# A change to a kernel

A Trainium2 kernel in raw Bass. Each change is traced through the code before it is run; then its result is given, and at the end why.

## The inputs

From the reference program:

~~~python
kernel_name = 'mk_flamingo_gated_d4_seqx_r8_9ae807'
~~~

The reference program's inputs, by name, type and shape:

~~~text
x: float32 [64, 64, 128]
ctx_768: float32 [64, 64, 96]
mask_BxS_bf1: bool [64, 64]
mask_BxS2_bf1: bool [64, 64]
g_xattn: float32 [4]
g_ffn: float32 [4]
L0_xattn_Wq: float32 [128, 1024]
L0_xattn_Wk: float32 [96, 1024]
L0_xattn_Wv: float32 [96, 1024]
L0_xattn_Wo: float32 [1024, 128]
L0_xattn_bo: float32 [128]
L0_ffn_Wg: float32 [128, 8]
L0_ffn_bg: float32 [8]
L0_ffn_W1: float32 [8, 128, 128]
L0_ffn_b1: float32 [8, 128]
L0_ffn_W2: float32 [8, 128, 128]
L0_ffn_b2: float32 [8, 128]
L1_xattn_Wq: float32 [128, 128]
L1_xattn_Wk: float32 [96, 128]
L1_xattn_Wv: float32 [96, 128]
L1_xattn_W_film_in: float32 [128, 256]
L1_xattn_b_film_in: float32 [256]
L1_xattn_W_film_out: float32 [128, 256]
L1_xattn_b_film_out: float32 [256]
L1_xattn_g_norm_in: float32 [128]
L1_xattn_b_norm_in: float32 [128]
L1_xattn_g_norm_out: float32 [128]
L1_xattn_b_norm_out: float32 [128]
L1_xattn_g_ffn: float32 [128]
L1_xattn_b_ffn: float32 [128]
L1_xattn_W1: float32 [128, 512]
L1_xattn_b1: float32 [512]
L1_xattn_W2: float32 [512, 128]
L1_xattn_b2: float32 [128]
L1_xattn_log_dt: float32 [128]
L1_xattn_A_re: float32 [128, 64]
L1_xattn_A_im: float32 [128, 64]
L1_xattn_C_re: float32 [128, 64]
L1_xattn_C_im: float32 [128, 64]
L1_xattn_D_skip: float32 [128]
L1_xattn_mod_gate: float32 []
L1_ffn_W1: float32 [128, 512]
L1_ffn_b1: float32 [512]
L1_ffn_W2: float32 [512, 128]
L1_ffn_b2: float32 [128]
L1_ffn_ln_gamma: float32 [128]
L1_ffn_ln_beta: float32 [128]
L1_ffn_Wr: float32 [128, 8]
L1_ffn_br: float32 [8]
L2_xattn_Wq: float32 [128, 512]
L2_xattn_Wk: float32 [96, 512]
L2_xattn_Wv: float32 [96, 512]
L2_xattn_Wout: float32 [512, 128]
L2_xattn_bout: float32 [128]
L2_ffn_w_gate: float32 [512, 128]
L2_ffn_w_up: float32 [512, 128]
L2_ffn_w_down: float32 [128, 512]
L3_xattn_Wq: float32 [128, 512]
L3_xattn_Wk: float32 [96, 512]
L3_xattn_Wv: float32 [96, 512]
L3_xattn_Wo: float32 [512, 128]
L3_xattn_bo: float32 [128]
L3_ffn_fast_b: float32 [16, 16]
L3_ffn_w_fc: float32 [512, 128]
L3_ffn_w_proj: float32 [128, 512]
L3_ffn_u: float32 [512, 16]
L3_ffn_v: float32 [16, 128]
L3_ffn_gate: float32 []
~~~

## The kernel

This version passes the check below. Parts that the changes do not touch are left out, as marked.

~~~python
from contextlib import ExitStack
import concourse.bass as bass
from concourse import mybir
ALU = mybir.AluOpType
ACT = mybir.ActivationFunctionType
AX = mybir.AxisListType
F32 = mybir.dt.float32
BF16 = mybir.dt.bfloat16
I32 = mybir.dt.int32
U8 = mybir.dt.uint8
P = 128
B, SEQ, D = 64, 64, 128
CTX, DC = 64, 96
TOK = B * SEQ
TILES = TOK // P
# ... lines 16 to 18 left out
EPS = 1e-5
EPSQ = 1e-5
# ... lines 21 to 27 stand in the diff
    def __init__(self, new):
        self.new, self.spare, self.used = new, [], [[]]
    def next_sublayer(self):
        if len(self.used) > 1:
            self.spare += self.used[-2]
        self.used.append([])
    def take(self, name, total=None):
        sem, base = self.spare.pop(0) if total and self.spare else (self.new(name), 0)
        if total:
            self.used[-1].append((sem, base + total))
        return Signal(sem, base, total)
# ... lines 39 to 51 left out
def allocate(nc, ctx):
    k = Parts()
    k.nc = nc
    k.sb = lambda name, shape, dt=F32: ctx.enter_context(nc.sbuf_tensor(name, shape, dt))
    k.semaphores = Semaphores(lambda name: ctx.enter_context(nc.semaphore(name)))
    k.sem = k.semaphores.take
    k.ps = ctx.enter_context(nc.psum_tensor("ps", [P, 8, BANK], F32))
# ... lines 59 to 63 left out
    k.gates = k.sb("gates", [P, 8])
    k.toep = k.sb("toeplitz", [P, D, SEQ])
    k.arena = k.sb("arena", [P, 30720])
# ... lines 67 to 73 left out
    k.xnT = k.sb("xnT", [P, 2, GT * P])
    return k
# ... lines 76 to 120 stand in the diff
        nc.gpsimd.memset(k.onesq[:], 1.0).then_inc(zero.sem, 1)
        e.wait_ge(zero.sem, zero.at(2))
# ... lines 123 to 126 left out
        nc.gpsimd.memset(k.ctxT[DC:P, :], 0.0).then_inc(zero.sem, 1)
        e.wait_ge(zero.sem, zero.at(5))
        nc.gpsimd.memset(k.ctxT[DC:DC + 1, :], 1.0).then_inc(zero.sem, 1)
# ... lines 130 to 135 stand in the diff
        for n in range(TILES // 4):
            e.wait_ge(laid.sem, laid.at(n - 7))
            for j in range(4):
                last = nc.tensor.transpose(k.ps[0:DC, n % 8, j * P:(j + 1) * P], ctx_tok[:, 4 * n + j, :], k.ident[:])
            last.then_inc(turned.sem, 1)
    def dve(e):
        k.ssm.dve_start(e)
        for n in range(TILES // 4):
            e.wait_ge(turned.sem, turned.at(n + 1))
            nc.vector.tensor_copy(k.ctxT[0:DC, n * BANK:(n + 1) * BANK], k.ps[0:DC, n % 8, :]).then_inc(laid.sem, 1)
    def act(e):
# ... lines 147 to 161 stand in the diff
    INNER = heads * DH
    NG = heads // 4
# ... lines 164 to 170 stand in the diff
    s_full, s_max, s_sub, s_exp = sem("scores"), sem("max"), sem("shifted"), sem("exp")
    s_sum, s_rec, s_prob = sem("sum"), sem("recip"), sem("probs")
    p_full, p_laid = sem("probsT_full"), sem("probsT_laid")
# ... lines 174 to 180 stand in the diff
    bo_row = cv.f32(D)
    w_T = cv.f32(3, C, P)
    mT = cv.f32(heads, D)
    mT_pair = mT.rearrange("p (c m) d -> p c m d", m=2)
    wvo = cv.f32(2, C, D)
    G = cv.f32(2, heads, P)
    VW = cv.f32(2, 2, C, D)
    PR = cv.f32(2, heads, CTX)
    PT = cv.f32(2, C, P)
    cg = cv.f32(2, P)
    mx = cv.f32(2, heads)
    sm = cv.f32(2, heads)
    rc = cv.f32(2, heads)
    ps = k.ps
    before = k.x_ready
# ... lines 196 to 208 stand in the diff
            if n % 4 == 0:
                e.wait_ge(w_laid.sem, w_laid.at(n // 4 - 3))
            if which == 0:
                last = nc.tensor.transpose(ps[:, n // 4 % 4, (n % 4) * P:(n % 4 + 1) * P], w_qk[:, 0, c * P:(c + 1) * P], k.ident[:])
            else:
                src = w_qk[0:DC, 1, c * P:(c + 1) * P] if which == 1 else w_v[0:DC, c * P:(c + 1) * P]
                last = nc.tensor.transpose(ps[:, n // 4 % 4, (n % 4) * P:(n % 4) * P + DC], src, k.ident[0:DC, 0:DC])
            if n % 4 == 3:
                last.then_inc(w_turned.sem, 1)
        e.wait_ge(w_laid.sem, w_laid.at(pairs // 4))
        for q in range(heads // 4):
            fold_v, q0 = divmod(q, C // 4)
            e.wait_ge(w_made.sem, w_made.at(2 * q - 2))
            for j in range(4):
                for m in range(2):
                    c, rows = 4 * q0 + j, slice(64 * m, 64 * m + 64)
                    last = nc.tensor.matmul(ps[0:DC, 4 + (2 * q + m) % 4, j * P:(j + 1) * P],
# ... lines 226 to 257 stand in the diff
    def ln_aggr(e, t, s):
        nc.vector.bn_aggr(k.mv[:, s, 0, :], k.stat[:, s, 0, :]).then_inc(mv_done.sem, 1)
# ... lines 260 to 270 left out
    def g_product(e, t, s, n):
# ... lines 272 to 274 left out
        for j in range(4):
            last = nc.tensor.matmul(ps[:, n % 2, j * P:(j + 1) * P], mT[:, 4 * n + j, :], cg[:, s, :], start=True, stop=True)
# ... lines 277 to 280 left out
    def v_product(e, t, s, b):
        if SB == 2:
            laid, count = (v1_laid, t) if b == 0 else (v0_laid, t + 1)
        else:
            laid, count = (v0_laid, t) if b == 0 else (v1_laid, t)
        e.wait_ge(laid.sem, laid.at(count))
        for n in range(C * D // BANK):
# ... lines 288 to 292 left out
    def pe_y(e, t, s):
# ... lines 294 to 298 left out
        for c in range(C):
            for b in range(2):
                last = nc.tensor.matmul(ps[64 * b:64 * b + 64, 2, 0:D], PT[:, s, c, 64 * b:64 * b + 64], VW[:, s, b, c, :],
                                        start=(c == 0), stop=(c == C - 1))
        last.then_inc(y_full.sem, 1)
    def pe_step(e, t, s):
# ... lines 305 to 327 left out
        if rounds:
            e.wait_ge(rounds.read.sem, rounds.read.at(t))
        if more(t, 1):
            e.wait_ge(xt_laid.sem, xt_laid.at(t + 2))
        for c in range(C):
# ... lines 333 to 339 stand in the diff
        xn_turn(e, 0, 0)
        pipelined_tiles(e, lambda t, s: pe_step(e, t, s))
        pe_y(e, TILES - 1, 1)
    def g_copy(e, t, s, n):
        e.wait_ge(g_full.sem, g_full.at(NG * t + n + 1))
        nc.scalar.copy(G[:, s, 4 * n:4 * n + 4, :], ps[:, n % 2, :].rearrange("p (h j) -> p h j", h=4)).then_inc(g_laid.sem, 1)
    def xn_copy(e, t, s):
        e.wait_ge(xt_full.sem, xt_full.at(t + 1))
        nc.scalar.copy(k.xnT[:, s, 0:P], ps[:, 3, 0:P]).then_inc(xt_laid.sem, 1)
    def act_step(e, t, s):
        o = 1 - s
        e.wait_ge(s_sub.sem, s_sub.at(t + 1))
        nc.scalar.activation(PR[:, s, :, :], PR[:, s, :, :], ACT.Exp, scale=SCALE).then_inc(s_exp.sem, 1)
# ... lines 353 to 356 left out
        src = ps[:, 6:8, :] if SB == 2 else ps[:, 7, :]
# ... lines 358 to 360 left out
        nc.scalar.copy(dst, src).then_inc(v1_laid.sem, 1)
# ... lines 362 to 367 left out
        if SB == 2:
            nc.scalar.copy(dst.rearrange("p (n w) -> p n w", n=2), ps[:, 2:4, :]).then_inc(p_laid.sem, 1)
# ... lines 370 to 375 stand in the diff
        pipelined_tiles(e, lambda t, s: act_step(e, t, s))
# ... lines 377 to 379 left out
    def dve_step(e, t, s):
        S = ps[:, 4:4 + SB, :].rearrange("p n (h j) -> p (n h) j", j=CTX)
# ... lines 382 to 386 left out
        nc.vector.tensor_tensor(PR[:, s, :, :], S, mx[:, s, :].unsqueeze(2).to_broadcast([P, heads, CTX]), ALU.subtract).then_inc(s_sub.sem, 1)
# ... lines 388 to 390 left out
        src = ps[:, 6:8, :] if SB == 2 else ps[:, 6, :]
# ... lines 392 to 394 left out
        nc.vector.tensor_copy(dst, src).then_inc(v0_laid.sem, 1)
# ... lines 396 to 402 left out
            dve_add(e, t - 1)
# ... lines 404 to 412 stand in the diff
        for t in range(2):
# ... lines 414 to 420 left out
    def pool_step(e, t, s):
# ... lines 422 to 424 left out
        nc.gpsimd.tensor_tensor(PR[:, s, :, :], PR[:, s, :, :], rc[:, s, :].unsqueeze(2).to_broadcast([P, heads, CTX]),
# ... lines 426 to 429 left out
        if ssm:
            ssm.pool_pair(e, t)
    def pool(e):
        e.wait_ge(before.sem, before.end)
        for t in range(2):
            ctx_copy(e, t, t)
# ... lines 436 to 442 stand in the diff
        self.stats, self.mv, self.ve, self.rs, self.out = (k.sem(f"{name}_{n}", GROUPS) for n in ("stats", "mv", "veps", "rstd", "normed"))
    def dve_stats(self, g):
        k = self.k
        for j in range(GT):
            last = k.nc.vector.bn_stats(k.stat[:, self.s, j, :], self.src(g, j))
# ... lines 448 to 461 left out
    def dve_apply(self, e, g, n):
        k = self.k
        e.wait_ge(self.rs.sem, self.rs.at(n + 1))
        for j in range(GT):
# ... lines 466 to 472 stand in the diff
    NR = 8
    GELU = ACT.Gelu if top1 else ACT.Gelu_apprx_tanh
    sem = lambda n, total=GROUPS: k.sem(f"{name}_{n}", total)
    w_in, made, xt_full, xt_laid = sem("w_loaded", None), sem("constants", 1), sem("xT_full"), sem("xT_laid")
# ... lines 477 to 480 left out
    r_step = sem("r_step", (5 if top1 else 3) * GROUPS)
# ... lines 482 to 488 stand in the diff
    b2 = cv.f32(D)
# ... lines 490 to 502 left out
    ps = k.ps
    before = k.x_ready
    k.x_ready = x_done
    ln = GroupNorm(k, name + "_ln", 0, lambda g, j: k.x[:, 4 * g + j, :], lambda g, j: k.xn[:, 0, j, :])
    ln2 = None if top1 else GroupNorm(k, name + "_ln2", 1, lambda g, j: k.xn[:, 0, j, :], lambda g, j: k.xn[:, 1, j, :])
    v = Parts()
    v.w1, v.w2, v.b1, v.b2, v.wr, v.br, v.gam, v.bet, v.cv, v.w_in, v.before = w1, w2, b1, b2, wr, br, gam, bet, cv, w_in, before
# ... lines 510 to 516 stand in the diff
    READY = 16 * len(n_loads)
# ... lines 518 to 529 left out
    def logits(e, n):
        if top1:
# ... lines 532 to 535 left out
        nc.tensor.matmul(ps[0:NR, 6, :], wr[:], xnT if top1 else ln2T[:], start=True, stop=True).then_inc(l_full.sem, 1)
# ... lines 537 to 540 left out
    def hidden(e, g, u):
        if u == 0:
            e.wait_ge(xt_laid.sem, xt_laid.at(g + 1))
        x, c = divmod(u, C)
        nc.tensor.matmul(ps[:, u % 2, :], w1[:, x, c * P:(c + 1) * P], xnT, start=True, stop=True).then_inc(h_full.sem, 1)
    def outputs(e, g, u):
        x, c = divmod(u, C)
# ... lines 548 to 561 left out
    def bias_term2(e, g):
# ... lines 563 to 565 left out
        last.then_inc(b_full.sem, 1)
    def pe(e):
        if "pe" in prep:
            prep["pe"](e)
        e.wait_ge(w_in.sem, w_in.at(READY))
# ... lines 571 to 596 left out
    def act(e):
        if "act" in prep:
            prep["act"](e)
        e.wait_ge(w_in.sem, w_in.at(READY))
        def copy_x(n):
            e.wait_ge(xt_full.sem, xt_full.at(n + 1))
            nc.scalar.copy(xnT, ps[:, 5, :]).then_inc(xt_laid.sem, 1)
        def copy_router_in(n):
            e.wait_ge(r2_full.sem, r2_full.at(n + 1))
            nc.scalar.activation(ln2T[:], ps[:, 2, :], ACT.Identity, bias=bet[:], scale=gam[:]).then_inc(r2_laid.sem, 1)
# ... lines 607 to 613 left out
        def body(g, more):
            for u in range(U):
# ... lines 616 to 618 left out
                if u == 5:
                    e.wait_ge(wt_full.sem, wt_full.at(g + 1))
                    nc.scalar.copy(wT[0:E, :], ps[0:E, 7, :]).then_inc(wt_laid.sem, 1)
# ... lines 622 to 630 left out
    def dve(e):
        if "dve" in prep:
            prep["dve"](e)
        e.wait_ge(before.sem, before.end)
        e.wait_ge(w_in.sem, w_in.at(READY))
        e.wait_ge(made.sem, made.at(1))
# ... lines 637 to 639 left out
        def router(g):
# ... lines 641 to 659 left out
            e.wait_ge(r_step.sem, r_step.at(steps * g + steps - 1 if top1 else steps * g + 1))
            nc.vector.tensor_scalar(s4[:], r4[:], k.gates[:, gate:gate + 1], None, ALU.mult).then_inc(r_step.sem, 1)
            e.wait_ge(r_step.sem, r_step.at(steps * g + steps if top1 else steps * g + 2))
# ... lines 663 to 685 left out
        def body(g, more):
# ... lines 687 to 696 left out
            for x in range(E):
                add_expert(g, x)
                if more and x == 0:
                    if top1:
# ... lines 701 to 704 left out
            e.wait_ge(b_full.sem, b_full.at(g + 1))
# ... lines 706 to 709 left out
    def pool(e):
        if "pool" in prep:
            prep["pool"](e)
        e.wait_ge(before.sem, before.end)
        for r in range(NR):
            ins = nc.gpsimd.memset(rank[:, r:r + 1], float(NR - r))
        ins.then_inc(made.sem, 1)
        e.wait_ge(made.sem, made.at(1))
        ln.pool_rstd(e, 0)
        if not top1:
            ln2.pool_rstd(e, 0)
        def body(g, more):
            if more:
                ln.pool_rstd(e, g + 1)
                if not top1:
# ... lines 725 to 731 stand in the diff
            (v.w2[:, :, 0, :], io["L0_ffn_W2"].rearrange("e f d -> f e d")),
            (v.b1[:, :, 0], io["L0_ffn_b1"].rearrange("e f -> f e")),
            (v.b2[0:8, :], io["L0_ffn_b2"]),
# ... lines 735 to 741 stand in the diff
    def __init__(self, k, io):
        self.k, self.io = k, io
        sem = lambda n: k.sem("ssm_" + n)
        self.w_in, self.scalar_step, self.step, self.started, self.paired, self.summed = (
            sem(n) for n in ("loaded", "scalar_step", "vector_step", "started", "pairs", "kernel_made"))
        self.stored, self.toep_in = sem("stored"), sem("toeplitz_in")
        self.Z = k.toep[:].rearrange("p a b -> p (a b)").rearrange("p (l c n) -> p l c n", l=self.L, c=2)
        self.padded = k.sb("ssm_padded_kernel", [P, 2 * self.L])
        self.z2 = k.sb("ssm_z_squared", [P, 3, self.N])
# ... lines 751 to 757 stand in the diff
        self.u, self.v, self.p, self.q, self.den, self.zr, self.zi = (cv.f32(self.N) for _ in range(7))
    def sp_load(self, e):
        io = self.io
        for dst, name in ((self.a_re, "A_re"), (self.a_im, "A_im"), (self.c_re, "C_re"), (self.c_im, "C_im")):
            e.dma_start(dst, io["L1_xattn_" + name]).then_inc(self.w_in.sem, 16)
        for dst, name in ((self.ldt, "log_dt"), (self.skip, "D_skip")):
            e.dma_start(dst, io["L1_xattn_" + name].rearrange("(p a) -> p a", a=1)).then_inc(self.w_in.sem, 16)
    def act_start(self, e):
        S = self.k.nc.scalar
        e.wait_ge(self.w_in.sem, 96)
        S.activation(self.dt, self.ldt, ACT.Exp).then_inc(self.scalar_step.sem, 1)
        e.wait_ge(self.scalar_step.sem, 1)
        S.activation(self.er, self.a_re, ACT.Exp, scale=self.dt).then_inc(self.scalar_step.sem, 1)
        e.wait_ge(self.step.sem, 7)
        S.activation(self.sn, self.red, ACT.Sin)
        S.activation(self.sh, self.red, ACT.Sin, scale=0.5).then_inc(self.scalar_step.sem, 1)
# ... lines 774 to 836 left out
    def pool_pair(self, e, t):
        if isinstance(t, int) and t == 0:
            return
        G, before, z2 = self.k.nc.gpsimd, self.Z[:, bass.ts(t - 1, 2), :, :], self.z2
# ... lines 841 to 846 left out
        G.tensor_tensor(self.t1[:].rearrange("p a c n -> p (a c) n"), before.rearrange("p a c n -> p (a c) n"), four(z2[:, 0, :]), ALU.mult)
        G.tensor_tensor(self.t2[:, :, 0, :], before[:, :, 1, :], two(z2[:, 2, :]), ALU.mult)
        G.tensor_tensor(self.t2[:, :, 1, :], before[:, :, 0, :], two(z2[:, 1, :]), ALU.mult).then_inc(self.paired.sem, 1)
# ... lines 850 to 852 left out
    def dve_sum(self, e):
# ... lines 854 to 860 left out
    def sp_matrices(self, e):
# ... lines 862 to 864 left out
        e.dma_start(self.scratch.rearrange("r d t -> d r t"), windows).then_inc(self.stored.sem, 16)
# ... lines 866 to 872 stand in the diff
    MASKED, TAKEN = -1e38, -3e38
    sem = lambda n, total=TILES: k.sem("a1_" + n, total)
# ... lines 875 to 881 stand in the diff
    wq, wk, wv = cv.f32(P), cv.f32(P), cv.f32(P)
# ... lines 883 to 898 left out
    cv.at = start_rings
    qT = cv.f32(2, P)
    kbd = cv.f32(2, 2, H, CTX)
    W = cv.f32(2, H, CTX)
# ... lines 903 to 907 left out
    aT = cv.f32(2, P)
# ... lines 909 to 915 stand in the diff
    w_in, w2_in, prep = sem("w_loaded", None), sem("masks_loaded", None), sem("prepared", 6)
# ... lines 917 to 923 left out
    e_done, sel_done, n_step, a_done = sem("exp"), sem("selected"), sem("norm_step", 3 * TILES), sem("attn")
# ... lines 925 to 930 stand in the diff
    z_step, x_done = sem("z_step", 2 * GROUPS), sem("x_done", GROUPS)
    k.x_ready = x_done
# ... lines 933 to 938 left out
    loads = [
        (wq, io1["Wq"]), (wk[0:DC, :], io1["Wk"]), (wv[0:DC, :], io1["Wv"]),
# ... lines 941 to 954 left out
    READY = 16 * len(loads)
    ctx_mask = io["mask_BxS2_bf1"].rearrange("(t b) j -> b t j", b=2)
# ... lines 957 to 963 stand in the diff
            for dst, src in masks:
                if len(src.shape) == 4:
                    src = src.rearrange("p a t j -> p (a t) j")
                e.dma_start(dst, src).then_inc(w2_in.sem, 16)
# ... lines 968 to 1009 left out
    def pool(e):
        e.wait_ge(before.sem, before.end)
        e.wait_ge(prep_p.sem, prep_p.at(1))
        e.wait_ge(prep_tt.sem, prep_tt.at(1))
        e.wait_ge(w_in.sem, w_in.at(READY))
# ... lines 1015 to 1054 left out
    def dve_prep(e):
        e.wait_ge(before.sem, before.end)
        e.wait_ge(w_in.sem, w_in.at(READY))
# ... lines 1058 to 1068 left out
        V.tensor_scalar(rows[:, 2:4, :], rows[:, 2:4, :], k.gates[:, GATE:GATE + 1], None, ALU.mult).then_inc(prep.sem, 1)
# ... lines 1070 to 1077 left out
    def topk_round(e, t, s, r):
        V = nc.vector
        src = W if r == 0 else W2
# ... lines 1081 to 1147 left out
    def dve(e):
# ... lines 1149 to 1165 left out
        for q in range(8):
            e.wait_ge(b_full.sem, b_full.at(q // 2 * 2 + 2))
# ... lines 1168 to 1193 left out
    def act_keys(e, t, s):
        e.wait_ge(k_full.sem, k_full.at(t + 1))
        for h in range(H):
            last = nc.scalar.activation(kbd[:, s, :, h, :], ps[:, 2, 0:P].rearrange("p (b j) -> p b j", b=2), ACT.Copy,
                                        scale=head_of[:, h:h + 1])
        last.then_inc(k_laid.sem, 1)
        e.wait_ge(q_full.sem, q_full.at(t + 1))
        nc.scalar.copy(qT[:, s, :], ps[:, 1, 0:P]).then_inc(q_laid.sem, 1)
    def act_scores(e, t, s):
# ... lines 1203 to 1205 left out
        nc.scalar.copy(flat(W[:, s, :, :]), ps[:, 3, 0:H * CTX]).then_inc(s_laid.sem, 1)
    def act_step(e, t, s):
# ... lines 1208 to 1212 left out
        nc.scalar.copy(vs[0:CTX, s, :, :].rearrange("p b d -> p (b d)"), ps[0:CTX, 4, 0:2 * D]).then_inc(v_laid.sem, 1)
        if film:
            e.wait_ge(a_full.sem, a_full.at(t))
            nc.scalar.copy(aT[0:CTX, o, :], ps[0:CTX, 5, 0:P]).then_inc(a_laid.sem, 1)
        if more(t, 2):
            e.wait_ge(xt_full.sem, xt_full.at(t + 3))
            nc.scalar.copy(k.xnT[:, s, 0:P], ps[:, 0, 0:P]).then_inc(xt_laid.sem, 1)
# ... lines 1220 to 1223 left out
        if film:
            e.wait_ge(c_full.sem, c_full.at(t))
            nc.scalar.copy(cT[:, o, :], ps[:, 6, 0:P]).then_inc(cT_laid.sem, 1)
# ... lines 1227 to 1230 left out
    def act_film(e, t, s):
# ... lines 1232 to 1235 left out
        nc.scalar.copy(FO[:, t, :], ps[:, 7, 2 * D:4 * D]).then_inc(f_laid.sem, 1)
    def act_last_film(e, t, s):
        e.wait_ge(a_full.sem, a_full.at(t + 1))
        nc.scalar.copy(aT[0:CTX, s, :], ps[0:CTX, 5, 0:P]).then_inc(a_laid.sem, 1)
        e.wait_ge(c_full.sem, c_full.at(t + 1))
        nc.scalar.copy(cT[:, s, :], ps[:, 6, 0:P]).then_inc(cT_laid.sem, 1)
        act_film(e, t, s)
    def act(e):
        e.wait_ge(before.sem, before.end)
        e.wait_ge(w_in.sem, w_in.at(READY))
        e.wait_ge(prep_p.sem, prep_p.at(1))
        e.wait_ge(prep_tt.sem, prep_tt.at(1))
        for t in range(2):
            e.wait_ge(xt_full.sem, xt_full.at(t + 1))
            nc.scalar.copy(k.xnT[:, t, 0:P], ps[:, 0, 0:P]).then_inc(xt_laid.sem, 1)
# ... lines 1251 to 1255 left out
        def turn_copy(n):
            e.wait_ge(ht_full.sem, ht_full.at(n + 1))
            nc.scalar.activation(hin, ps[:, 0, :], ACT.Identity, bias=cols[:, 1:2], scale=cols[:, 0:1]).then_inc(ht_laid.sem, 1)
# ... lines 1259 to 1271 left out
    def pe_keys(e, t, s):
        e.wait_ge(k_laid.sem, k_laid.at(t))
        e.nop(nofuse=True)
        T.matmul(ps[:, 2, 0:P], wk, k.ctxT[:, bass.ts(t, P)], start=True, stop=True).then_inc(k_full.sem, 1)
    def pe_query(e, t, s):
        e.wait_ge(xt_laid.sem, xt_laid.at(t + 1))
        e.wait_ge(q_laid.sem, q_laid.at(t))
        T.matmul(ps[:, 1, 0:P], wq, k.xnT[:, s, 0:P], start=True, stop=True).then_inc(q_full.sem, 1)
# ... lines 1280 to 1327 left out
    def pe(e):
# ... lines 1329 to 1334 left out
        e.wait_ge(w_in.sem, w_in.at(READY))
# ... lines 1336 to 1346 left out
        e.wait_ge(k.ssm.toep_in.sem, 32)
        for q in range(0, 8, 2):
# ... lines 1349 to 1355 left out
            last.then_inc(b_full.sem, 2)
# ... lines 1357 to 1389 left out
    return dict(sp=sp, pe=pe, act=act, dve=dve, pool=pool)
class Thresholds:
    BITS = 31
    def __init__(self, k, io):
        self.k, self.io = k, io
        sem = lambda n: k.sem("thr_" + n)
        self.w_in, self.ready, self.counted, self.total, self.read, self.step = (sem(n) for n in ("loaded", "ready", "counted", "totals", "totals_read", "step"))
        self.abs = k.sb("thr_abs", [P, 1024 + 8])
        self.hits = k.sb("thr_hits", [P, 2, 1024 + 8], BF16)
        self.need = k.sb("thr_need", [P, 8])
        self.count = k.sb("thr_count", [P, 8])
        self.cur = k.sb("thr_found", [P, 8], I32)
        self.cand = k.sb("thr_candidate", [P, 8], I32)
        self.bit = k.sb("thr_bit", [P, 8], I32)
        self.enough = k.sb("thr_enough", [P, 8], I32)
        self.sets = [(0, 512, P * 512), (512, 512, P * 512), (1024, 4, P * 4), (1028, 1, P)]
    def sp(self, e):
        io, a = self.io, self.abs
        with self.k.nc.allow_non_contiguous_dma(reason="biases are small"):
            e.dma_start(a[:, 0:512], io["L1_ffn_W1"]).then_inc(self.w_in.sem, 16)
            e.dma_start(a[:, 512:1024].rearrange("p (c d) -> p c d", c=4), io["L1_ffn_W2"].rearrange("(c p) d -> p c d", p=P)).then_inc(self.w_in.sem, 16)
            e.dma_start(a[:, 1024:1028], io["L1_ffn_b1"].rearrange("(c p) -> p c", p=P)).then_inc(self.w_in.sem, 16)
            e.dma_start(a[:, 1028:1029], io["L1_ffn_b2"].rearrange("(p a) -> p a", a=1)).then_inc(self.w_in.sem, 16)
    def dve_start(self, e):
# ... lines 1414 to 1421 left out
        e.wait_ge(self.w_in.sem, self.w_in.at(64))
        bits = self.abs[:, 0:1029].bitcast(I32)
        V.tensor_scalar(bits, bits, 0x7FFFFFFF, None, ALU.bitwise_and).then_inc(self.ready.sem, 1)
        e.wait_ge(self.ready.sem, self.ready.at(1))
    def dve_round(self, e, t):
        V = self.k.nc.vector
        first, last = isinstance(t, int) and t == 0, isinstance(t, int) and t == self.BITS
        if not first:
            e.wait_ge(self.total.sem, self.total.at(t))
# ... lines 1431 to 1442 left out
        for i, (at, n, _) in enumerate(self.sets):
# ... lines 1444 to 1448 left out
    def pe_total(self, e, t):
        e.wait_ge(self.counted.sem, self.counted.at(t + 1))
        self.k.nc.tensor.matmul(self.k.ps[:, 2, D:D + 8], self.k.onesq[:], self.count[:], start=True, stop=True).then_inc(self.total.sem, 1)
# ... lines 1452 to 1454 left out
def ffn1(k, io):
    th = k.thresholds
    def loads(k, io, v):
# ... lines 1458 to 1469 left out
    def prepare(k, io, v):
        V = k.nc.vector
        step, ready = k.sem("f1_perturb_step"), k.sem("f1_perturbed")
        m1, m2, q, a2 = (v.cv.f32(512) for _ in range(4))
        def dve(e):
            e.wait_ge(v.before.sem, v.before.end)
            e.wait_ge(v.w_in.sem, v.w_in.at(16 * len(v.loads)))
# ... lines 1477 to 1482 left out
            def perturb(dst, w, a, i, rows=slice(0, P), only=None):
                width = w.shape[-1]
# ... lines 1485 to 1499 left out
            go(V.tensor_scalar(a2[0:2, 0:D].bitcast(I32), v.b2[0:2, :].bitcast(I32), 0x7FFFFFFF, None, ALU.bitwise_and))
            perturb(v.b2[0:2, :], v.b2[0:2, :], a2[0:2, 0:D], 3, slice(0, 2), k.ident[0:2, 1:2])
            V.drain().then_inc(ready.sem, 1)
# ... lines 1503 to 1510 stand in the diff
    sem = lambda n, total=TILES: k.sem("f2_" + n, total)
    w_in, w_sum, w_tot, w_tern = sem("w_loaded", None), sem("w_sums", 1), sem("w_totals", 1), sem("w_ternary", 1)
    w_step, w_turned, w_laid = sem("w_step", 7), sem("w_turned", 3), sem("w_laid", 3)
# ... lines 1514 to 1516 left out
    ht_full, ht_laid, y_full, x_step, x_done = sem("hT_full"), sem("hT_laid"), sem("y_full"), sem("x_added"), sem("x_done", GROUPS)
# ... lines 1518 to 1524 stand in the diff
    wT = cv.bf16(3, HID)
    identb = cv.bf16(P)
    sums, mean, inv = cv.f32(4), cv.f32(4), cv.f32(4)
    am, sc, cgt, cut = cv.f32(GT), cv.f32(GT), cv.f32(2, GT), cv.f32(2, GT)
# ... lines 1529 to 1535 left out
    junk = cv.f32(HID)
# ... lines 1537 to 1543 stand in the diff
    T, V, S = nc.tensor, nc.vector, nc.scalar
# ... lines 1545 to 1558 left out
    def scales(e, g):
        V.tensor_scalar(cgt[:, 0, :], am[:], mean[:, 0:1], None, ALU.mult)
        V.tensor_scalar(cut[:, 0, :], am[:], mean[:, 1:2], None, ALU.mult).then_inc(q_step.sem, 1)
    def dve(e):
        e.wait_ge(before.sem, before.end)
        e.wait_ge(w_in.sem, w_in.at(48))
# ... lines 1565 to 1576 left out
        V.tensor_scalar(mean[:, 2:3], mean[:, 2:3], k.gates[:, GATE:GATE + 1], None, ALU.mult).then_inc(w_step.sem, 1)
# ... lines 1578 to 1583 left out
        def body(g, more):
# ... lines 1585 to 1587 left out
            for j in range(GT):
# ... lines 1589 to 1592 left out
                V.scalar_tensor_tensor(h[:, s, :], ps[:, 2 + s, :], cut[:, 0, j:j + 1], r2[:, s, :], ALU.mult, ALU.mult).then_inc(h_done.sem, 1)
# ... lines 1594 to 1615 left out
        def add(g, j, end=False):
# ... lines 1617 to 1620 left out
            if end:
                e.wait_ge(x_step.sem, x_step.at(t + 1))
                e.nop(nofuse=True)
                e.sem_inc(x_done.sem, 1)
        pipelined_groups(e, body)
    def pe(e):
# ... lines 1627 to 1633 left out
        e.wait_ge(w_laid.sem, w_laid.at(3))
# ... lines 1635 to 1670 left out
    def act(e):
        for i in range(3):
            e.wait_ge(w_turned.sem, w_turned.at(i + 1))
            S.copy(wT[:, i, :], bank16(4 + i)[:, 0:HID]).then_inc(w_laid.sem, 1)
        def turn_copy(n):
            e.wait_ge(qt_full.sem, qt_full.at(n + 1))
            S.copy(qT[:], bank16(4)[:, 0:GT * P]).then_inc(qt_laid.sem, 1)
        turn_copy(0)
        def relu(g, j):
# ... lines 1680 to 1683 left out
            S.activation(r[:, s, :], ps[:, s, :], ACT.Relu, scale=cgt[:, 0, j:j + 1]).then_inc(r_done.sem, 1)
        def body(g, more):
            relu(g, 0)
            for j in range(GT):
# ... lines 1688 to 1691 left out
                S.copy(hT[:, s, :], bank16(5 + s)[:, 0:HID]).then_inc(ht_laid.sem, 1)
# ... lines 1693 to 1695 left out
    def pool(e):
        e.wait_ge(before.sem, before.end)
        ln.pool_rstd(e, 0)
        def body(g, more):
            for j in range(GT):
# ... lines 1701 to 1703 left out
                if j == 0 and more:
# ... lines 1705 to 1711 stand in the diff
    sem = lambda n, total=GROUPS: k.sem("f3_" + n, total)
    w_in, w_step, w_low, w_ready = sem("w_loaded", None), sem("w_step", 6), sem("low_rank", 1), sem("w_ready", 1)
    w_turned, w_laid = sem("w_turned", 2), sem("w_laid", 2)
    u_full, u_laid, t_full, t_laid = (sem(n, 1) for n in ("uT_full", "uT_laid", "fv_full", "fv_laid"))
    xt_full, xt_laid, o_full, x_done = (sem(n) for n in ("xT_full", "xT_laid", "o_full", "x_done"))
    h_full, r_done, h_laid = (sem(n, IC * GROUPS) for n in ("h_full", "relu", "squared"))
# ... lines 1718 to 1724 stand in the diff
    un, uT = cv.f32(IC, R), cv.f32(IC, P)
    fbT, vn, fv = cv.f32(R), cv.f32(D), cv.f32(D)
    gate = cv.f32(1)
    s5, i5 = cv.f32(IC + 1), cv.f32(IC + 1)
    r, hT = cv.f32(2, GT * P), cv.f32(2, GT * P)
# ... lines 1730 to 1736 stand in the diff
                (un, io["L3_ffn_u"].rearrange("(c p) r -> p c r", p=P)), (fbT[0:R, :], io["L3_ffn_fast_b"].rearrange("i j -> j i")),
                (vn[0:R, :], io["L3_ffn_v"]), (gate, io["L3_ffn_gate"].rearrange("(a n) -> a n", a=1).partition_broadcast(P)),
            ):
                e.dma_start(dst, src).then_inc(w_in.sem, 16)
    def dve(e):
        e.wait_ge(before.sem, before.end)
        e.wait_ge(w_in.sem, w_in.at(96))
# ... lines 1744 to 1769 left out
        V.scalar_tensor_tensor(tf[:], ps[:, 2, :].rearrange("p (c d) -> p c d", c=IC), gate[:], tf[:], ALU.mult, ALU.add).then_inc(w_ready.sem, 1)
        for i, dst in enumerate((wfT[:], wpT.rearrange("p c d -> p (c d)"))):
            e.wait_ge(w_turned.sem, w_turned.at(i + 1))
            V.tensor_scalar(dst, ps[:, 3 + i, :], 1.0 if i == 0 else k.gates[:, GATE:GATE + 1], None, ALU.mult).then_inc(w_laid.sem, 1)
# ... lines 1774 to 1788 left out
    def pe(e):
        e.wait_ge(w_in.sem, w_in.at(96))
        e.wait_ge(before.sem, before.end)
# ... lines 1792 to 1805 left out
        e.wait_ge(w_laid.sem, w_laid.at(2))
# ... lines 1807 to 1837 left out
    def act(e):
        def turn_copy(n):
            e.wait_ge(xt_full.sem, xt_full.at(n + 1))
            S.copy(xnT, ps[:, 0, :]).then_inc(xt_laid.sem, 1)
# ... lines 1842 to 1849 left out
    def pool(e):
        e.wait_ge(before.sem, before.end)
# ... lines 1852 to 1859 left out
    return dict(sp=sp, pe=pe, act=act, dve=dve, pool=pool)
def store(k, io):
    nc = k.nc
    out_done = k.sem("out_stored")
    before = k.x_ready
    def sp(e):
        e.wait_ge(before.sem, before.end)
# ... lines 1867 to 1894 stand in the diff
            for part in parts:
                if "sp" in part:
                    part["sp"](e)
        @block.tensor
        def _(e):
            for part in parts:
# ... lines 1901 to 1903 left out
        def _(e):
            for part in parts:
# ... lines 1906 to 1908 left out
        def _(e):
            for part in parts:
# ... lines 1911 to 1913 left out
        def _(e):
            for part in parts:
                if "pool" in part:
                    part["pool"](e)
def kernel(**inputs):
# ... lines 1919 to 1922 left out
    arrays, io = {}, {}
    for name, value in inputs.items():
        a = np.ascontiguousarray(value)
        if a.dtype == np.bool_:
# ... lines 1927 to 1930 left out
        io[name] = nc.dram_tensor(name, a.shape, mybir.dt.from_np(a.dtype), kind="ExternalInput").ap()
# ... lines 1932 to 1934 left out
~~~

## The check

Each version is built for the chip and then run in the instruction-level simulator with its race detector on. The run must end, and the outputs must be finite and agree with the reference within bounds. A version can fail by a data race, a semaphore race, a deadlock, NaN or inf, wrong values, a read of memory that it has not written, or a refusal by the build. The simulator fills memory that was never written with NaN and refuses most reads of bytes that still belong to an earlier tile.

## Change 1, to the kernel above

~~~diff
--- before.py
+++ after.py
@@ -21,7 +21,7 @@
 ROUND = 12582912.0
 class Signal:
     def __init__(self, sem, base, total):
-        self.sem, self.base, self.end = sem, base, base + (total or 0)
+        self.sem, self.base, self.end = sem, base, base + (total or 1)
     def at(self, count):
         return self.base + (max(count, 0) if isinstance(count, int) else count)
 class Semaphores:
@@ -76,45 +76,39 @@
 class Parts:
     pass
 class Carve:
-    def __init__(self, k, start=0):
-        self.k, self.at = k, start
-    def f32(self, *shape):
+    def __init__(self, space, start=0):
+        self.space, self.at, self.size = space, start, space.shape[1]
+    def cut(self, shape, dtype, per_word):
         n = 1
         for s in shape:
             n *= s
-        v = self.k.arena[:, self.at:self.at + n]
-        self.at += n
-        assert self.at <= 30720, self.at
+        v = self.space[:, self.at:self.at + n // per_word]
+        self.at += n // per_word
+        assert self.at <= self.size, self.at
+        if dtype != F32:
+            v = v.bitcast(dtype)
         if len(shape) == 1:
             return v
         names = " ".join(f"a{i}" for i in range(len(shape)))
         return v.rearrange(f"p ({names}) -> p {names}", **{f"a{i}": s for i, s in enumerate(shape[:-1])})
+    def f32(self, *shape):
+        return self.cut(shape, F32, 1)
     def bf16(self, *shape):
-        n = 1
-        for s in shape:
-            n *= s
-        v = self.k.arena[:, self.at:self.at + n // 2].bitcast(BF16)
-        self.at += n // 2
-        assert self.at <= 30720, self.at
-        if len(shape) == 1:
-            return v
-        names = " ".join(f"a{i}" for i in range(len(shape)))
-        return v.rearrange(f"p ({names}) -> p {names}", **{f"a{i}": s for i, s in enumerate(shape[:-1])})
+        return self.cut(shape, BF16, 2)
 def setup(k, io):
     nc = k.nc
     c_in, g_in, zero, made, turned, laid, tanh = (k.sem("setup_" + n) for n in (
         "ctx_loaded", "gates_loaded", "zeroed", "constants", "ctx_turned", "ctx_laid", "gates_ready"))
     x_in, ready = k.sem("setup_x_loaded"), k.sem("setup_done", 1)
-    carve = Carve(k)
+    carve = Carve(k.arena, 24032)
     ctx_tok = carve.f32(TILES, DC)
     graw = carve.f32(8)
     def sp(e):
         e.dma_start(ctx_tok[:], io["ctx_768"].rearrange("b s c -> (b s) c").rearrange("(t p) c -> p t c", p=P)).then_inc(c_in.sem, 16)
-        k.ssm.sp_load(e)
-        k.thresholds.sp(e)
-        e.dma_start(k.x[:], io["x"].rearrange("b s c -> (b s) c").rearrange("(t p) c -> p t c", p=P)).then_inc(x_in.sem, 16)
         e.dma_start(graw[:, 0:4], io["g_xattn"].rearrange("(a n) -> a n", a=1).partition_broadcast(P)).then_inc(g_in.sem, 16)
         e.dma_start(graw[:, 4:8], io["g_ffn"].rearrange("(a n) -> a n", a=1).partition_broadcast(P)).then_inc(g_in.sem, 16)
+        k.ssm.sp_load(e)
+        e.dma_start(k.x[:], io["x"].rearrange("b s c -> (b s) c").rearrange("(t p) c -> p t c", p=P)).then_inc(x_in.sem, 16)
     def pool(e):
         nc.gpsimd.memset(k.ident[:], 0.0).then_inc(zero.sem, 1)
         e.wait_ge(zero.sem, zero.at(1))
@@ -130,6 +124,12 @@
         e.wait_ge(zero.sem, zero.at(6))
         nc.gpsimd.affine_select(out=k.ident[:], in_=k.ident[:], compare_op=ALU.not_equal, fill=1.0, base=0,
                                 pattern=[[-1, P]], channel_multiplier=1).then_inc(made.sem, 1)
+    def pool_ready(e):
+        e.wait_ge(x_in.sem, x_in.at(16))
+        e.wait_ge(laid.sem, laid.at(TILES // 4))
+        e.wait_ge(made.sem, made.at(1))
+        e.wait_ge(tanh.sem, tanh.at(1))
+        e.sem_inc(ready.sem, 1)
     def pe(e):
         e.wait_ge(made.sem, made.at(1))
         e.wait_ge(c_in.sem, c_in.at(16))
@@ -147,15 +147,12 @@
         k.ssm.act_start(e)
         e.wait_ge(g_in.sem, g_in.at(32))
         nc.scalar.activation(k.gates[:], graw[:], ACT.Tanh).then_inc(tanh.sem, 1)
-        e.wait_ge(x_in.sem, x_in.at(16))
-        e.wait_ge(laid.sem, laid.at(TILES // 4))
-        e.wait_ge(made.sem, made.at(1))
-        e.wait_ge(tanh.sem, tanh.at(1))
-        e.sem_inc(ready.sem, 1)
+    k.gates_ready = tanh
     k.x_ready = ready
-    return dict(sp=sp, pool=pool, pe=pe, dve=dve, act=act)
-def attention(k, io, name, heads, wq, wk, wv, wo, bo, gate, rounds=None, ssm=None):
-    nc = k.nc
+    k.context_laid, k.context_tiles = laid, TILES // 4
+    return dict(sp=sp, pool=pool, pe=pe, dve=dve, act=act), dict(pool=pool_ready)
+def attention(k, io, name, heads, wq, wk, wv, wo, bo, gate, freed, start, rounds=None, ssm=None):
+    nc, gates_ready = k.nc, k.gates_ready
     DH = 64
     SCALE = DH ** -0.5
     C = heads // 2
@@ -164,7 +161,7 @@
     SB = heads * CTX // BANK
     sem = lambda n, total=TILES: k.sem(f"{name}_{n}", total)
     w_in, w_turned, w_laid = sem("w_loaded", None), sem("w_turned", 3 * C // 4), sem("w_laid", 3 * C // 4)
-    w_made, w_copied, bias_made = sem("w_folded", 2 * (heads // 4) + 1), sem("w_fold_copied", heads // 4), sem("bias_made", 1)
+    w_made, w_copied, rows_zeroed = sem("w_folded", 2 * (heads // 4) + 1), sem("w_fold_copied", heads // 4), sem("rows_zeroed", 2)
     st_done, mv_done, ve_done, rs_done, xn_done = (sem("ln_" + n) for n in ("stats", "mv", "veps", "rstd", "xn"))
     xt_full, xt_laid = sem("xnT_full"), sem("xnT_laid")
     g_full, g_laid = sem("g_full", NG * TILES), sem("g_laid", NG * TILES)
@@ -174,7 +171,7 @@
     v_full, v0_laid, v1_laid = sem("v_full", 2 * TILES), sem("v0_laid"), sem("v1_laid")
     y_full, x_done = sem("y_full"), sem("x_done")
     c_laid = sem("ctx_tile")
-    cv = Carve(k)
+    cv = Carve(k.arena, start)
     w_qk = cv.f32(2, INNER)
     w_v = cv.f32(INNER)
     w_o = cv.f32(C, D)
@@ -196,13 +193,17 @@
     k.x_ready = x_done
     pairs = 3 * C
     def sp(e):
-        e.wait_ge(before.sem, before.end)
+        if freed:
+            e.wait_ge(freed.sem, freed.end)
         e.dma_start(w_qk[:, 0, :], io[wq]).then_inc(w_in.sem, 16)
         e.dma_start(w_qk[0:DC, 1, :], io[wk]).then_inc(w_in.sem, 16)
         e.dma_start(w_v[0:DC, :], io[wv]).then_inc(w_in.sem, 16)
         e.dma_start(w_o[:], io[wo].rearrange("(c p) d -> p c d", p=P)).then_inc(w_in.sem, 16)
         e.dma_start(bo_row[DC:DC + 1, :], io[bo].rearrange("(a d) -> a d", a=1)).then_inc(w_in.sem, 16)
     def fold_pe(e):
+        e.wait_ge(k.context_laid.sem, k.context_laid.at(k.context_tiles))
+        if freed:
+            e.wait_ge(freed.sem, freed.end)
         e.wait_ge(w_in.sem, w_in.at(80))
         for n in range(pairs):
             which, c = divmod(n, C)
@@ -226,32 +227,36 @@
                                             w_T[rows, 2 if fold_v else 1, c, 0:DC],
                                             w_o[rows, c, :] if fold_v else w_T[rows, 0, c, :], start=True, stop=True)
             last.then_inc(w_copied.sem, 1)
-    def fold_dve(e):
-        e.wait_ge(before.sem, before.end)
-        nc.vector.memset(mT[DC:P, :, :], 0.0)
-        nc.vector.memset(wvo[DC:P, :, :, :], 0.0).then_inc(bias_made.sem, 1)
+    def fold_pool(e):
+        if freed:
+            e.wait_ge(freed.sem, freed.end)
+        nc.gpsimd.memset(mT[DC:P, :, :], 0.0).then_inc(rows_zeroed.sem, 1)
+        e.wait_ge(rows_zeroed.sem, rows_zeroed.at(1))
+        nc.gpsimd.memset(wvo[DC:P, :, :, :], 0.0).then_inc(rows_zeroed.sem, 1)
+        e.wait_ge(rows_zeroed.sem, rows_zeroed.at(2))
+    def fold_act(e):
         for n in range(pairs // 4):
             e.wait_ge(w_turned.sem, w_turned.at(n + 1))
             c0 = 4 * n % C
             src = ps[:, n % 4, :].rearrange("p (c d) -> p c d", c=4)
             if 4 * n < C:
-                nc.vector.tensor_copy(w_T[:, 0, c0:c0 + 4, :], src).then_inc(w_laid.sem, 1)
+                nc.scalar.copy(w_T[:, 0, c0:c0 + 4, :], src).then_inc(w_laid.sem, 1)
             else:
-                nc.vector.tensor_copy(w_T[:, 4 * n // C, c0:c0 + 4, 0:DC], src[:, :, 0:DC]).then_inc(w_laid.sem, 1)
+                nc.scalar.copy(w_T[:, 4 * n // C, c0:c0 + 4, 0:DC], src[:, :, 0:DC]).then_inc(w_laid.sem, 1)
+        e.wait_ge(gates_ready.sem, gates_ready.end)
         for q in range(heads // 4):
             fold_v, q0 = divmod(q, C // 4)
             e.wait_ge(w_copied.sem, w_copied.at(q + 1))
             for m in range(2):
                 src = ps[0:DC, 4 + (2 * q + m) % 4, :].rearrange("p (c d) -> p c d", c=4)
                 if fold_v:
-                    nc.vector.tensor_scalar(wvo[0:DC, m, 4 * q0:4 * q0 + 4, :], src, k.gates[0:DC, gate:gate + 1], None,
-                                            ALU.mult).then_inc(w_made.sem, 1)
+                    nc.scalar.activation(wvo[0:DC, m, 4 * q0:4 * q0 + 4, :], src, ACT.Copy,
+                                         scale=k.gates[0:DC, gate:gate + 1]).then_inc(w_made.sem, 1)
                 else:
-                    nc.vector.tensor_copy(mT_pair[0:DC, 4 * q0:4 * q0 + 4, m, :], src).then_inc(w_made.sem, 1)
-        e.wait_ge(w_in.sem, w_in.at(80))
-        e.wait_ge(bias_made.sem, bias_made.at(1))
-        nc.vector.tensor_scalar(wvo[DC:DC + 1, 0, 0, :], bo_row[DC:DC + 1, :], k.gates[DC:DC + 1, gate:gate + 1], None,
-                                ALU.mult).then_inc(w_made.sem, 1)
+                    nc.scalar.copy(mT_pair[0:DC, 4 * q0:4 * q0 + 4, m, :], src).then_inc(w_made.sem, 1)
+        e.wait_ge(rows_zeroed.sem, rows_zeroed.at(2))
+        nc.scalar.activation(wvo[DC:DC + 1, 0, 0, :], bo_row[DC:DC + 1, :], ACT.Copy,
+                             scale=k.gates[DC:DC + 1, gate:gate + 1]).then_inc(w_made.sem, 1)
     FOLDED = 2 * (heads // 4) + 1
     def ln_stats(e, t, s):
         nc.vector.bn_stats(k.stat[:, s, 0, :], k.x[:, t, :]).then_inc(st_done.sem, 1)
@@ -333,7 +338,7 @@
             last = nc.tensor.transpose(ps[:, 2 + c // 4, c % 4 * P:(c % 4 + 1) * P], PR[:, s, 2 * c:2 * c + 2, :], k.ident[:])
         last.then_inc(p_full.sem, 1)
     def pe(e):
-        fold_pe(e)
+        e.wait_ge(before.sem, before.end)
         e.wait_ge(w_made.sem, w_made.at(FOLDED))
         for n in range(NG):
             g_product(e, 0, 0, n)
@@ -370,6 +375,7 @@
         else:
             nc.scalar.copy(dst, ps[:, 2, :]).then_inc(p_laid.sem, 1)
     def act(e):
+        e.wait_ge(before.sem, before.end)
         for n in range(NG):
             g_copy(e, 0, 0, n)
         xn_copy(e, 0, 0)
@@ -404,9 +410,9 @@
         if rounds:
             rounds.dve_round(e, t)
     def dve(e):
-        fold_dve(e)
         if rounds:
             rounds.dve_start(e)
+        e.wait_ge(before.sem, before.end)
         for t in range(2):
             ln_stats(e, t, t)
         e.wait_ge(st_done.sem, st_done.at(2))
@@ -436,7 +442,7 @@
         for t in range(2):
             ln_pool(e, t, t)
         pipelined_tiles(e, lambda t, s: pool_step(e, t, s))
-    return dict(sp=sp, pe=pe, act=act, dve=dve, pool=pool)
+    return dict(pe=pe, act=act, dve=dve, pool=pool), dict(sp=sp, pe=fold_pe, act=fold_act, pool=fold_pool)
 class GroupNorm:
     def __init__(self, k, name, slot, src, dst):
         self.k, self.s, self.src, self.dst = k, slot, src, dst
@@ -466,7 +472,7 @@
             last = k.nc.vector.tensor_scalar(self.dst(g, j), self.src(g, j), k.mv[:, self.s, j, 0:1], k.rstd[:, self.s, j:j + 1],
                                              ALU.subtract, ALU.mult)
         last.then_inc(self.out.sem, 1)
-def experts(k, io, name, top1, gate, loads, prepare=None):
+def experts(k, io, name, top1, gate, loads, freed, space, start=0, prepare=None):
     nc = k.nc
     E, C = (8, 1) if top1 else (2, 4)
     U = E * C
@@ -482,7 +488,7 @@
     wt_full, wt_laid, b_full, x_done = sem("weightsT"), sem("weightsT_laid"), sem("bias_full"), sem("x_done")
     if not top1:
         r2_full, r2_laid = sem("router_in_full"), sem("router_in_laid")
-    cv = Carve(k)
+    cv = Carve(space, start)
     w1 = cv.f32(E, C * P)
     w2 = cv.f32(E, C, D)
     b1 = cv.f32(E, C)
@@ -510,7 +516,7 @@
     n_loads = v.loads = loads(k, io, v)
     prep = prepare(k, io, v) if prepare else {}
     def sp(e):
-        e.wait_ge(before.sem, before.end)
+        e.wait_ge(freed.sem, freed.end)
         for dst, src in n_loads:
             with nc.allow_non_contiguous_dma(reason="biases are small"):
                 e.dma_start(dst, src).then_inc(w_in.sem, 16)
@@ -725,7 +731,7 @@
                     ln2.pool_rstd(e, g + 1)
         pipelined_groups(e, body)
     return dict(sp=sp, pe=pe, act=act, dve=dve, pool=pool)
-def ffn0(k, io):
+def ffn0(k, io, freed):
     def loads(k, io, v):
         return [
             (v.w1, io["L0_ffn_W1"].rearrange("e d f -> d e f")),
@@ -735,7 +741,7 @@
             (v.wr, io["L0_ffn_Wg"]),
             (v.br[0:8, :], io["L0_ffn_bg"].rearrange("(n a) -> n a", a=1)),
         ]
-    return experts(k, io, "f0", True, 4, loads)
+    return experts(k, io, "f0", True, 4, loads, freed, k.arena, 25000)
 class StateSpaceKernel:
     N, L = 64, SEQ
     PAIRS = L // 2
@@ -751,7 +757,7 @@
         self.t1 = k.sb("ssm_product", [P, 2, 2, self.N])
         self.t2 = k.sb("ssm_cross_product", [P, 2, 2, self.N])
         self.scratch = k.nc.dram_tensor("ssm_toeplitz_scratch", (SEQ, D, SEQ), F32).ap()
-        cv = Carve(k, 26624)
+        cv = Carve(k.arena, 27200)
         self.a_re, self.a_im, self.c_re, self.c_im = (cv.f32(self.N) for _ in range(4))
         self.ldt, self.dt, self.skip = cv.f32(1), cv.f32(1), cv.f32(1)
         self.ang, self.turns, self.red, self.half, self.er, self.sn, self.sh = (cv.f32(self.N) for _ in range(7))
@@ -866,7 +872,7 @@
         e.wait_ge(self.stored.sem, 16)
         for b in range(2):
             e.dma_start(self.k.toep[b * SEQ:(b + 1) * SEQ, :, :], self.scratch).then_inc(self.toep_in.sem, 16)
-def attention_ssm(k, io):
+def attention_ssm(k, io, freed):
     nc = k.nc
     H, DH, KTOP, GATE, HID = 4, 32, 32, 1, 4
     SCALE = float(DH) ** -0.5
@@ -875,7 +881,7 @@
     io1 = {n[len("L1_xattn_"):]: v for n, v in io.items() if n.startswith("L1_xattn_")}
     before = k.x_ready
     ps = k.ps
-    cv = Carve(k)
+    cv = Carve(k.arena)
     U = cv.f32(TILES, D)
     XS = cv.f32(TILES, D)
     FO = cv.f32(TILES, 2 * D)
@@ -909,7 +915,7 @@
     cT = cv.f32(2, P)
     F = cv.f32(2, 2 * D)
     cg = cv.f32(2, P)
-    cv2 = Carve(k, start_rings)
+    cv2 = Carve(k.arena, start_rings)
     hin = cv2.f32(GT * P)
     hT = cv2.f32(2, GT * P)
     gb = cv2.f32(1)
@@ -925,6 +931,7 @@
     a_full, a_laid, c_full, cT_laid, f_full, f_laid = (sem(n) for n in ("attnT_full", "attnT_laid", "cT_full", "cT_laid", "film_full", "film_laid"))
     xs_step, xs_done = sem("xs_step"), sem("xs_done")
     b_full, b_laid = sem("conv_full", 8), sem("conv_laid", 8)
+    k.conv_done = b_full
     y_step, y_done = sem("y_step", 2 * GROUPS), sem("y_done", GROUPS)
     hid_full, hid_laid = sem("hid_full", HID * GROUPS), sem("hid_laid", HID * GROUPS)
     ht_full, ht_laid, o_full, o_added = (sem(n, GROUPS) for n in ("hinT_full", "hinT_laid", "ffn_full", "ffn_added"))
@@ -957,7 +964,7 @@
     masks = [(mask8[b * SEQ:(b + 1) * SEQ, :].rearrange("p (t j) -> p t j", j=CTX), ctx_mask[b:b + 1].partition_broadcast(SEQ)) for b in range(2)]
     masks.append((tm8[0:TILES, :], io["mask_BxS_bf1"].rearrange("b s -> (b s)").rearrange("(t p) -> t p", p=P)))
     def sp(e):
-        e.wait_ge(before.sem, before.end)
+        e.wait_ge(freed.sem, freed.end)
         with nc.allow_non_contiguous_dma(reason="per-channel columns are small"):
             for dst, src in loads:
                 e.dma_start(dst, src).then_inc(w_in.sem, 16)
@@ -1503,8 +1510,9 @@
         def pe(e):
             e.wait_ge(ready.sem, ready.at(1))
         return dict(dve=dve, pe=pe, act=pe)
-    return experts(k, io, "f1", False, 5, loads, prepare)
-def ffn2(k, io):
+    toep = k.toep[:].rearrange("p a b -> p (a b)")
+    return experts(k, io, "f1", False, 5, loads, k.conv_done, toep, 0, prepare)
+def ffn2(k, io, freed, start):
     nc, ps = k.nc, k.ps
     GATE, IC = 6, 4
     HID = IC * P
@@ -1518,7 +1526,7 @@
     before = k.x_ready
     k.x_ready = x_done
     ln = GroupNorm(k, "f2_ln", 0, lambda g, j: k.x[:, 4 * g + j, :], lambda g, j: k.xn[:, 0, j, :])
-    cv = Carve(k)
+    cv = Carve(k.arena, start)
     wraw = cv.f32(3, HID)
     wt = cv.f32(3, HID)
     wb = cv.bf16(3, HID)
@@ -1537,7 +1545,7 @@
     onesq = k.onesq
     bank16 = lambda b: ps[:, b, :].bitcast(BF16)
     def sp(e):
-        e.wait_ge(before.sem, before.end)
+        e.wait_ge(freed.sem, freed.end)
         e.dma_start(wraw[:, 0, :].rearrange("p (c d) -> p c d", c=IC), io["L2_ffn_w_gate"].rearrange("(c p) d -> p c d", p=P)).then_inc(w_in.sem, 16)
         e.dma_start(wraw[:, 1, :].rearrange("p (c d) -> p c d", c=IC), io["L2_ffn_w_up"].rearrange("(c p) d -> p c d", p=P)).then_inc(w_in.sem, 16)
         e.dma_start(wraw[:, 2, :], io["L2_ffn_w_down"]).then_inc(w_in.sem, 16)
@@ -1705,7 +1713,7 @@
                     ln.pool_rstd(e, g + 1)
         pipelined_groups(e, body)
     return dict(sp=sp, pe=pe, act=act, dve=dve, pool=pool)
-def ffn3(k, io):
+def ffn3(k, io, freed, start):
     nc, ps = k.nc, k.ps
     GATE, IC, R = 7, 4, 16
     HID = IC * P
@@ -1718,7 +1726,7 @@
     before = k.x_ready
     k.x_ready = x_done
     ln = GroupNorm(k, "f3_ln", 0, lambda g, j: k.x[:, 4 * g + j, :], lambda g, j: k.xn[:, 0, j, :])
-    cv = Carve(k)
+    cv = Carve(k.arena, start)
     wf, wp = cv.f32(IC, D), cv.f32(HID)
     tf, tp = cv.f32(IC, D), cv.f32(HID)
     wfT, wpT = cv.f32(HID), cv.f32(IC, D)
@@ -1730,7 +1738,7 @@
     xnT = k.xnT[:, 0, :]
     T, V, S = nc.tensor, nc.vector, nc.scalar
     def sp(e):
-        e.wait_ge(before.sem, before.end)
+        e.wait_ge(freed.sem, freed.end)
         with nc.allow_non_contiguous_dma(reason="a 16 by 16 matrix, transposed"):
             for dst, src in (
                 (wf, io["L3_ffn_w_fc"].rearrange("(c p) d -> p c d", p=P)), (wp, io["L3_ffn_w_proj"]),
@@ -1867,28 +1875,39 @@
         e.dma_start(io["out"].rearrange("b s c -> (b s) c").rearrange("(t p) c -> p t c", p=P), k.x[:]).then_inc(out_done.sem, 16)
         e.wait_ge(out_done.sem, out_done.at(16))
     return dict(sp=sp)
-def build_program(nc, io, upto=99, start=0):
+def build_program(nc, io, upto=99):
     with ExitStack() as ctx:
         k = allocate(nc, ctx)
         k.thresholds = Thresholds(k, io)
         k.ssm = StateSpaceKernel(k, io)
-        parts = [setup(k, io)]
-        sublayers = [
-            lambda: attention(k, io, "a0", 16, "L0_xattn_Wq", "L0_xattn_Wk", "L0_xattn_Wv", "L0_xattn_Wo", "L0_xattn_bo", 0, k.thresholds, k.ssm),
-            lambda: ffn0(k, io),
-            lambda: attention_ssm(k, io),
-            lambda: ffn1(k, io),
-            lambda: attention(k, io, "a2", 8, "L2_xattn_Wq", "L2_xattn_Wk", "L2_xattn_Wv", "L2_xattn_Wout", "L2_xattn_bout", 2),
-            lambda: ffn2(k, io),
-            lambda: attention(k, io, "a3", 8, "L3_xattn_Wq", "L3_xattn_Wk", "L3_xattn_Wv", "L3_xattn_Wo", "L3_xattn_bo", 3),
-            lambda: ffn3(k, io),
-        ]
-        for make in sublayers[start:upto]:
-            k.semaphores.next_sublayer()
-            parts.append(make())
-            if len(parts) == 2:
-                parts.append(dict(dve=k.ssm.dve_sum, sp=k.ssm.sp_matrices))
-        parts.append(store(k, io))
+        new = k.semaphores.next_sublayer
+        first, first_ready = setup(k, io)
+        loaded = k.x_ready
+        new()
+        attn0, fold0 = attention(k, io, "a0", 16, "L0_xattn_Wq", "L0_xattn_Wk", "L0_xattn_Wv", "L0_xattn_Wo", "L0_xattn_bo", 0,
+                                 None, 0, k.thresholds, k.ssm)
+        attn0_done = k.x_ready
+        new()
+        ff0 = ffn0(k, io, loaded)
+        new()
+        attn1 = attention_ssm(k, io, attn0_done)
+        attn1_done = k.x_ready
+        new()
+        ff1 = ffn1(k, io)
+        new()
+        attn2, fold2 = attention(k, io, "a2", 8, "L2_xattn_Wq", "L2_xattn_Wk", "L2_xattn_Wv", "L2_xattn_Wout", "L2_xattn_bout", 2,
+                                 attn1_done, 0)
+        attn2_done = k.x_ready
+        new()
+        ff2 = ffn2(k, io, attn1_done, 12300)
+        new()
+        attn3, fold3 = attention(k, io, "a3", 8, "L3_xattn_Wq", "L3_xattn_Wk", "L3_xattn_Wv", "L3_xattn_Wo", "L3_xattn_bo", 3,
+                                 attn2_done, 0)
+        new()
+        ff3 = ffn3(k, io, attn1_done, 23700)
+        queue = [first, dict(sp=k.thresholds.sp), first_ready, fold0, attn0, ff0, dict(dve=k.ssm.dve_sum, sp=k.ssm.sp_matrices), attn1, fold2, ff1, attn2, fold3, ff2, attn3, ff3,
+                 store(k, io)]
+        parts = queue[:upto]
         block = ctx.enter_context(nc.Block())
         @block.sync
         def _(e):
~~~

### Trace

1. The diff, in order.
 - `Signal.end` becomes `total or 1`.
 - `Carve` takes a space and its own size.
 - Setup's carve moves to arena word 24032. Its loads are reordered, and the final waits move from `act` to `pool_ready`. `k.gates_ready` and `k.context_laid` are new.
 - `attention` takes `freed, start`. The fold splits into `fold_pe` (PE), `fold_act` (ScalarE, PSUM banks 0-7) and `fold_pool`, and is returned separately.
 - `experts`, `ffn2`, `ffn3` and `attention_ssm` take `freed` and a place. The state-space carve moves to 27200, `ffn0` to 25000 and `ffn1` into `k.toep`.
 - `build_program` queues `fold2` before `ff1` and `fold3` before `ff2`.

2. `end`. `gates_ready` is `tanh`, taken without a total, so its end is 0 + 1 = 1. One increment, on the Tanh activation, meets it. Signals with totals keep their ends. This closes.

3. Arena of `a0`, 16 heads: 2048 + 1024 + 1024 + 128 + 3072 + 2048 + 2048 + 4096 + 4096 + 2048 + 2048 + 256 + 96 = 24032 words. `ctx_tok` starts there, plus 3072 + 8 gives 27112, below 27200. So fold0's loads, which wait for nothing, touch no setup buffer. With 8 heads the sum is 12208, below `ff2`'s 12300. The left-out carve lines prevent the totals of `experts`, `attention_ssm` and `ffn2`.

4. Does setup still complete? Pool's `pool_ready` waits `x_in` 16, `laid` 8, `made` 1 and `tanh` 1. The producers are SP, DVE, Pool itself earlier, and ACT. ACT's `act_start` needs DVE's step 7, and that DVE part comes before any fold. Thresholds' loads follow without a wait. No cycle appears in the printed lines.

5. fold0 on PSUM. Setup's transposes fill banks `n % 8` and DVE empties them. `fold_pe` waits `k.context_laid.at(8)`, so all eight copies are finished before its first transpose. `attn0`'s PE then waits `w_made.at(FOLDED)`, that is 9, before reusing banks. For fold0 the PSUM handover is closed by that wait.

6. fold operands. `rows_zeroed` at 2 precedes ACT's write of row `DC`. `bo_row` is loaded under `w_in`, on which PE waits for 80 before the transposes whose results ACT waits for. `scale=k.gates[...]` follows the `gates_ready` wait. The memsets start at partition 96 and stay off rows 0-95. The Trainium skill's ScalarE page allows a per-partition scale and PSUM input. These close.

7. `freed` for the weights. `ff1` loads into `k.toep` after `conv_done`, which is `b_full`: four increments of 2 give 8, and they sit on the matmuls that read the Toeplitz data. fold2 loads after `attn1_done`, fold3 after `attn2_done`, both owners of arena word 0 onward. Recycled semaphores: `a2` can draw on `a1`'s, and its fold starts only past `a1`'s end. `ff1` drew earlier from the same list, so the two differ. `ff0`'s working words past 27200 meet the state-space carve; whether `dve_sum` still needs `skip` lies in left-out lines.

8. fold3 and then `ff2` on PSUM, with 8 heads: C = 4, pairs = 12. PE transposes three groups into banks 0, 1, 2 and waits `w_laid.at(3)`, so ACT has emptied those. Then q = 0 writes banks 4 and 5, waiting `w_made.at(-2)`, which is `at(0)`; q = 1 writes banks 6 and 7, waiting `w_made.at(0)`. Both waits ask for nothing from this fold. `fold_pe` ends at `last.then_inc(w_copied.sem, 1)`.
 ACT then reads `ps[0:DC, 4 + (2 * q + m) % 4, :]`, banks 4, 5, 6, 7, incrementing `w_made` each time. Who waits for these reads? Only `attn3`'s PE, with `w_made.at(FOLDED)`, which is 5, and that stands after `ff2` in the queue.

9. What orders `ff2`'s PE after ACT's read of bank 4? ACT's first act in `ff2` is `e.wait_ge(w_turned.sem, w_turned.at(i + 1))`, then a copy from `bank16(4 + i)`; for i = 0 that is bank 4. PE therefore writes bank 4 before any ACT increment of `ff2` exists. Its possible predecessors are DVE's ternary preparation, the `w_in` load and `before`, the end of `attn2`. None follows fold3's ACT reads of banks 4 to 7, which come after `attn2` on ACT's queue. ACT order does not hold PE back. So the read of bank 4 by `nc.scalar.copy(mT_pair[...], src)` and PE's transposes into bank 4 have no semaphore path between them. The same holds for banks 5 and 6 in the first round.

10. fold2 and `ff1`, which comes sooner. The fold again leaves ACT reading banks 4-7, without a PE wait after it. `ff1`'s PE waits `ready` (from DVE's perturbation) and `w_in`; then `xnT` turns land in bank 5, as `nc.scalar.copy(xnT, ps[:, 5, :])` shows. Group 0's turn comes from DVE's normalization with Pool's `rstd`. The `prep["act"]` function only waits; it increments nothing that PE could see. PE's exact first lines in `experts` are left out, but the printed ACT side offers no increment tied to the fold.

11. Did the previous version avoid this? Its fold opened attention's own PE and DVE streams, and PE waited `w_made.at(FOLDED)` straight afterwards. Moving the fold ahead of another sublayer separated the matmuls from that wait. The PSUM page of the Trainium skill says TensorE writing a bank × quadrant that ScalarE reads is a collision, not arbitrated by hardware, so semaphores must guard it.

12. Could timing hide it? DVE's weight preparation is long, so actual overlap is not certain; but the race detector concerns accesses that nothing orders, and step 9 finds no path. Deadlock, operand legality and space showed no printed fault. The forecast is an unordered PSUM access between ScalarE's folded-weight copies and PE's next sublayer, met first around bank 5 at `ff1` and again at bank 4 in `ff2`.

Verdict before the run: it fails with a data race (chance of passing: 21 in 100).

### Result

The version failed with a data race.

~~~text
PsumBankConflict: PSUM bank conflict (core 0): PE WRITE(ps) and the earlier Activation READ(ps) both use PSUM bank 5, partitions 0-31, and nothing orders them: the earlier instruction is Activation instruction #929 and engine PE is only synchronized with Activation instructions through #927.
Prior Instruction I-3644 : ACT TensorCopy out=[dt.float32@arena_set+3840:[[30720, 96], [256, 4], [1, 128]]] in=[dt.float32@ps_set+2560:[[4096, 96], [1, 512]]]  update:S[a0_w_folded]++1
Current Instruction I-1754 :  PE Matmult wait:S[f0_xT_laid]>=8 out=[dt.float32@ps_set+2560:[[4096, 128], [1, 128]]] in=[dt.float32@ident_set:[[128, 128], [1, 128]], dt.float32@xn_set:[[1024, 128], [1, 128]]] start_tensor_calc=True stop_tensor_calc=True is_transpose=True tile_size=(128, 128) tile_position=(0, 0) 
~~~

## Trying a fix

Step 10 of the trace found this. Output word 3840 is `mT_pair` for m = 1 with 8 heads, so #929 is fold2's bank 5 copy, on the recycled `a0_w_folded`; the PE transpose, on the recycled `f0_xT_laid`, is `ff1`'s. `fold_pe` must itself wait for those copies.

~~~diff
--- before.py
+++ after.py
@@ -228,4 +228,5 @@
                                             w_o[rows, c, :] if fold_v else w_T[rows, 0, c, :], start=True, stop=True)
             last.then_inc(w_copied.sem, 1)
+        e.wait_ge(w_made.sem, w_made.at(FOLDED))
     def fold_pool(e):
         if freed:
~~~

The wait counts 5 increments for 8 heads and 9 for 16, all from ACT and the last one after every fold read, so `ff1` and `ff2` find banks 4 to 7 released. ACT needs only `fold_pe`'s earlier matmuls, the gates and Pool's memsets, so no cycle arises. The main risk is a hidden second fault, such as `ff0`'s words past 27200 meeting `skip` before `dve_sum`, which rests on left-out lines. Chance of passing: 77 in 100.

The patched version passed the check.

The pass confirms that the pair is ordered; a chip run was not made. The wait cures the fault and covers fold3 before `ff2` too. It gives up the overlap of the next sublayer's PE work with the fold's copies, and waits one count more than they need, for the bias row. The `skip` risk was a guess at left-out lines; no fault showed.

## Why change 1 failed

The deciding rule is on the Trainium skill's PSUM page: a TensorE write and a ScalarE read of one bank × quadrant need a semaphore between them. Before the change, PE waited `w_made.at(FOLDED)` straight after `fold_pe`, so no other sublayer's matmul came between. A chip can be harmed: a collision error, or bank 5 overwritten before it is copied; whether the two overlap in time on a chip was not tried.

The trace in hindsight. Step 10 decided it. Step 1 is false in one place: "`attention_ssm` take `freed` and a place". Its signature is `attention_ssm(k, io, freed)` and its carve stays at `Carve(k.arena)`, start 0. The sums 24032, 27112 and 12208 recount correctly.

Step 9's second fault, fold3 against `ff2` on bank 4, was not run separately; the added wait in `fold_pe` serves that fold too, so the patched version lacks it. Steps 9 and 10 leaned on left-out lines of PE in `ff2` and `experts`; the message settles only `ff1`. Step 10 is also wrong that PE's first lines in `experts` are left out: the `prep` call and the `w_in` wait are printed, and the lines after them are left out.

Step 7 left open whether `dve_sum` still needs `skip` after `ff0`. The patched version keeps that order and passed, so no such fault showed in this check. Step 12's "DVE's weight preparation is long" is a guess.

To carry over. When a preparation block is moved ahead of another sublayer, check each PSUM bank it leaves being read: the wait that once followed on the writing engine may now stand after the next writer of that bank.
